# A change to a kernel

A Trainium2 kernel in raw Bass. Each change is traced through the code before it is run; then its result is given, and at the end why.

## The inputs

From the reference program:

~~~python
kernel_name = 'mk_cond_resid_d4_seqx_r4_45e015'
~~~

The reference program's inputs, by name, type and shape:

~~~text
x: float32 [2, 1024, 256]
cond_1024: float32 [2, 256]
L0_cond_W_q: float32 [256, 256]
L0_cond_b_q: float32 [256]
L0_cond_W_kv: float32 [256, 512]
L0_cond_b_kv: float32 [512]
L0_cond_no_op_k: float32 [1, 16, 1, 16]
L0_cond_no_op_v: float32 [1, 16, 1, 16]
L0_cond_W_proj: float32 [256, 256]
L0_cond_b_proj: float32 [256]
L1_cond_router_w: float32 [8, 256]
L1_cond_router_t_w: float32 [8, 256]
L1_cond_router_bias: float32 [8]
L1_cond_sw1: float32 [512, 256]
L1_cond_sw3: float32 [512, 256]
L1_cond_sw2: float32 [256, 512]
L1_cond_rw1: float32 [8, 128, 256]
L1_cond_rw2: float32 [8, 256, 128]
L2_cond_weight_matrix: float32 [512, 256]
L2_cond_W_proj: float32 [256, 256]
L2_cond_b_proj: float32 [256]
L3_cond_Wx: float32 [256, 1024]
L3_cond_Wh: float32 [256, 1024]
L3_cond_b: float32 [1024]
~~~

## The kernel

This version passes the check below. Parts that the changes do not touch are left out, as marked.

~~~python
from contextlib import ExitStack
import concourse.bass as bass
from concourse import mybir
F32 = mybir.dt.float32
ALU = mybir.AluOpType
ACT = mybir.ActivationFunctionType
AX = mybir.AxisListType
PE_ENGINE = mybir.EngineType.PE
P = 128
B, T, D = 2, 1024, 256
C = D // P
HEADS = 16
HS = 512
E = 8
G4 = 4 * D
TOP_K = 2
EPS = 1e-9
U = 8
NB = U * B
BATCHES = T // U
LEAD = 3
READY = 2 * U
J = 4
HC = D // J
GI, GF, GO, GC = 0, 1, 2, 3
# ... lines 26 to 32 stand in the diff
    at = 0
    for name, width in (("cond", C * B), ("b_q", C), ("b_kv", 2 * C), ("no_k", C), ("no_v", C),
                        ("b_proj2", C), ("router", C * E), ("router_t", C * E), ("router_bias", E),
                        ("head", C * HEADS), ("before", E * E), ("ident", P), ("own", NB), ("pick", P),
                        ("sum_tiles", NB), ("mine", 2 * E), ("b_proj", D)):
        SMALL[name] = (at, at + width)
        at += width
    return at
N_SMALL = _pack_small()
def cond_stack_kernel(nc, x, small, wkv, wq, wproj, up, we, down, wproj2, wu, wx, wh, bias_z, y):
    ctx = ExitStack()
    with ctx:
        def sb(name, shape):
            return ctx.enter_context(nc.sbuf_tensor(name, shape, F32))
        def sem(name):
            return ctx.enter_context(nc.semaphore(name))
        small_sb = sb("small_sb", [P, N_SMALL])
        wkv_sb = sb("wkv_sb", [P, C, 2 * D])
        wq_sb = sb("wq_sb", [P, C, D])
        wproj_sb = sb("wproj_sb", [P, C, D])
        up_sb = sb("up_sb", [P, C, J, 4 * P])
        we_sb = sb("we_sb", [P, C, D])
        down_sb = sb("down_sb", [P, C, BLOCKS, P])
        wproj2_sb = sb("wproj2_sb", [P, C, D])
        wu_sb = sb("wu_sb", [P, C, D])
        wx_sb = sb("wx_sb", [P, C, G4])
        wh_sb = sb("wh_sb", [P, C, G4])
        bias_sb = sb("bias_sb", [P, 4, HC])
# ... lines 61 to 63 left out
        cond = part("cond", "p (c b) -> p c b", c=C)
# ... lines 65 to 67 left out
        b_proj2 = part("b_proj2")
        router = part("router", "p (c e) -> p c e", c=C)
        router_t = part("router_t", "p (c e) -> p c e", c=C)
        router_bias = part("router_bias")
        head = part("head", "p (c h) -> p c h", c=C)
        before = part("before", "p (e f) -> p e f", e=E)
# ... lines 74 to 76 left out
        sum_tiles = part("sum_tiles")
        mine = part("mine", "p (i e) -> p i e", e=E)
# ... lines 79 to 86 left out
        value_w = sb("value_w", [P, D])
        route_t = sb("route_t", [P, E])
        u_in = sb("u_in", [P, C, B])
        u_act = sb("u_act", [P, C, B])
        cond_t = sb("cond_t", [P, C, B])
        down_e = sb("down_e", [P, BLOCKS, D])
        x_first = sb("x_first", [P, LEAD, C, NB])
        x_s = sb("x_s", [P, C, NB])
        x_a = sb("x_a", [P, C, NB])
        w1_first = sb("w1_first", [B * HEADS, LEAD * NB])
        own_both = sb("own_both", [P, 2 * NB])
        x1_first = sb("x1_first", [P, C, J, 32])
        fall_both = sb("fall_both", [P, 2, E])
        w1 = sb("w1", [B * HEADS, NB])
        w1_own = sb("w1_own", [P, NB])
        x1 = sb("x1", [P, C, J, 32])
        fall = sb("fall", [P, E])
        one = sb("one", [P, E])
        half = sb("half", [P, 1])
        ratio = sb("ratio", [P, E])
        lead = sb("lead", [P, E, E])
        s_sum = sb("s_sum", [P, E])
        s_all = sb("s_all", [P, E])
        num = sb("num", [P, E])
        rest = sb("rest", [P, E])
        sel = sb("sel", [P, E])
        beats = sb("beats", [P, E, E])
        ties = sb("ties", [P, E, E])
        rank = sb("rank", [P, E])
        top = sb("top", [P, E])
        s_top = sb("s_top", [P, E])
# ... lines 118 to 122 left out
        comb = sb("comb", [P, E])
        comb_b = sb("comb_b", [P, E])
        comb_mine = sb("comb_mine", [P, 2, E])
# ... lines 126 to 131 left out
        hid_t = sb("hid_t", [P, BLOCKS * 32])
        partial = sb("partial", [P, D])
        x3 = sb("x3", [P, C, 2 * NB])
        half_h = sb("half_h", [P, C, NB])
        y_sb = sb("y_sb", [P, C, NB])
        WIN = 2 * U
        h_ring = sb("h_ring", [P, U, C, WIN])
        NCELL = C * B
        f_act = sb("f_act", [P, NCELL])
# ... lines 141 to 156 stand in the diff
        units = bank[5]
        scores_b = bank[5][0:B * HEADS, 0:NB]
        route_b = bank[5][:, 32:32 + E]
        partial_b = bank[7][:, 0:D]
        x3_b = bank[7][:, D:D + C * NB].rearrange("p (c t) -> p c t", c=C)
# ... lines 162 to 167 stand in the diff
                                            "wx", "wh", "bias_z", "x_first")}
        cleared = sem("cleared")
        bank_clear = sem("bank_clear")
        wx_scaled = sem("wx_scaled")
        wh_scaled = sem("wh_scaled")
        kv_made = sem("kv_made")
        kv_out = sem("kv_out")
        diff_made = sem("diff_made")
# ... lines 176 to 179 left out
        value_out = sem("value_out")
        we_ident = sem("we_ident")
        fold_made = sem("fold_made")
        fold_out = sem("fold_out")
        u_made = sem("u_made")
        u_in_out = sem("u_in_out")
        u_out = sem("u_out")
        cond_made = sem("cond_made")
        cond_done = sem("cond_done")
# ... lines 189 to 211 left out
        hid_a_out = sem("hid_a_out")
        hid_s_out = sem("hid_s_out")
        hid_e_out = sem("hid_e_out")
        hid_st = sem("hid_st")
        hid_e0t = sem("hid_e0t")
        hid_e1t = sem("hid_e1t")
        down_made = sem("down_made")
# ... lines 219 to 238 stand in the diff
        cell = sem("cell")
        cell_tanh = sem("cell_tanh")
        hid = sem("hid")
        h_read = sem("h_read")
        y_made = sem("y_made")
        y_stored = sem("y_stored")
        block = ctx.enter_context(nc.Block())
        @block.sync
        def _(sp):
# ... lines 248 to 252 left out
            for name, dst, src in (("wproj", wproj_sb, wproj), ("we", we_sb, we), ("down", down_sb, down),
                                   ("up", up_sb, up), ("wproj2", wproj2_sb, wproj2), ("wu", wu_sb, wu)):
                sp.dma_start(dst[:], src).then_inc(w_in[name], 16)
            sp.dma_start(bias_sb[:], bias_z).then_inc(w_in["bias_z"], 16)
# ... lines 257 to 266 left out
            sp.sem_inc(x_ready, READY + U)
            with sp.Fori(0, BATCHES) as i:
                sp.wait_ge(x1_out, i * U + (READY + U))
                load_a(x[bass.ds(i + LEAD, 1), :, :].rearrange("n p k -> p (n k)"))
                sp.wait_ge(route_made, i * U + (READY + U))
                load_s(x[bass.ds(i + (LEAD + 1), 1), :, :].rearrange("n p k -> p (n k)"))
                sp.wait_ge(xa_in, i * 16 + 32)
                sp.wait_ge(xs_in, i * 16 + 32)
                sp.sem_inc(x_ready, U)
                sp.wait_ge(y_made, i * U + U)
                sp.dma_start(y[bass.ds(i, 1), :, :].rearrange("n p k -> p (n k)"),
                             y_sb[:].rearrange("p c t -> p (c t)")).then_inc(y_stored, 16)
            sp.wait_ge(y_stored, 16 * (BATCHES + 1))
# ... lines 280 to 288 stand in the diff
            pool.memset(w1_own[:, :], 0.0).then_inc(cleared, 1)
            pool.memset(value_w[:, :], 0.0).then_inc(cleared, 1)
            pool.memset(own_both[:, :], 0.0).then_inc(cleared, 1)
            pool.memset(x1_first[:], 0.0).then_inc(cleared, 1)
            pool.memset(x1[:], 0.0).then_inc(cleared, 1)
            pool.memset(route_t[:, :], 0.0).then_inc(cleared, 1)
            pool.memset(h_ring[:, :, :, :], 0.0).then_inc(cleared, 1)
# ... lines 296 to 301 left out
            def add_eight(terms, out, at):
                pool.wait_ge(gate_step, at)
                pool.tensor_tensor(terms[:, :, 0:4], terms[:, :, 0:4], terms[:, :, 4:8], ALU.add).then_inc(gate_step, 1)
                pool.wait_ge(gate_step, at + 1)
                pool.tensor_tensor(terms[:, :, 0:2], terms[:, :, 0:2], terms[:, :, 2:4], ALU.add).then_inc(gate_step, 1)
                pool.wait_ge(gate_step, at + 2)
                pool.tensor_tensor(out, terms[:, :, 0:1], terms[:, :, 1:2], ALU.add).then_inc(gate_step, 1)
            def gates(count, u_tanh):
                rivals = sel[:, :].unsqueeze(1).to_broadcast([P, E, E])
                own_sel = sel[:, :].unsqueeze(2).to_broadcast([P, E, E])
                pool.sem_clear(gate_step)
                pool.wait_ge(fall_out, count)
                pool.tensor_tensor(num[:, :], one[:, :], u_tanh, ALU.add)
# ... lines 315 to 321 left out
                pool.tensor_tensor(rest[:, :], num[:, :], one[:, :], ALU.add).then_inc(s_in, U)
                pool.wait_ge(s_out, count)
                pool.tensor_tensor(sel[:, :], s_all[:, :], router_bias, ALU.add).then_inc(gate_step, 1)
# ... lines 325 to 332 left out
                pool.tensor_tensor(beats[:, :, :], beats[:, :, :], ties[:, :, :], ALU.add).then_inc(gate_step, 1)
# ... lines 334 to 341 left out
                pool.tensor_scalar(den_eps[:, :], den[:, :], EPS, None, ALU.add).then_inc(inv_in, U)
                pool.tensor_scalar(den_ok[:, :], den[:, :], EPS, None, ALU.is_gt).then_inc(gate_step, 1)
                pool.wait_ge(gate_step, 21)
                pool.tensor_scalar(bad[:, :], den_ok[:, :], -1.0 / TOP_K, 1.0 / TOP_K, ALU.mult,
                                   ALU.add).then_inc(gate_step, 1)
                pool.tensor_tensor(s_top[:, :], s_top[:, :], den_ok[:, :].to_broadcast([P, E]),
                                   ALU.mult).then_inc(gate_step, 1)
                pool.wait_ge(gate_step, 23)
                pool.tensor_tensor(comb_b[:, :], top[:, :], bad[:, :].to_broadcast([P, E]),
                                   ALU.mult).then_inc(gate_step, 1)
                pool.wait_ge(inv_out, count)
                pool.tensor_tensor(comb[:, :], s_top[:, :], inv[:, :].to_broadcast([P, E]),
                                   ALU.mult).then_inc(gate_step, 1)
                pool.wait_ge(gate_step, 25)
                pool.tensor_tensor(comb[:, :], comb[:, :], comb_b[:, :], ALU.add).then_inc(gate_step, 1)
                pool.wait_ge(gate_step, 26)
                pool.tensor_tensor(comb_mine[:, :, :], comb[:, :].unsqueeze(1).to_broadcast([P, 2, E]), mine,
# ... lines 359 to 362 left out
                pool.wait_ge(gelu_out, count)
                return pool.tensor_tensor(hid_e[:, :].rearrange("p (e n) -> p e n", e=2), gelu_act[:, :, :],
                                          gate_w[:, :].unsqueeze(2).to_broadcast([P, 2, P]), ALU.mult)
            def move():
                return pool.tensor_copy(x3[:, :, 0:NB], x3[:, :, NB:2 * NB])
            gates(U, fall_both[:, 0, :])
            weigh(U).then_inc(hid_e_out, U)
# ... lines 370 to 376 stand in the diff
                weigh(i * U + (READY + U)).then_inc(hid_e_out, U)
                pool.wait_ge(hid, i * U + (READY + U + 1))
                pool.tensor_tensor(half_h[:].rearrange("p c (u b) -> p u c b", b=B), h_ring[:, :, :, WIN - B:WIN],
                                   half[:, :].unsqueeze(2).unsqueeze(3).to_broadcast([P, U, C, B]),
                                   ALU.mult).then_inc(h_read, U)
                pool.wait_ge(h_read, i * U + (READY + 2 * U))
                pool.wait_ge(y_stored, i * 16 + 16)
                pool.tensor_tensor(y_sb[:, :, :], x3[:, :, 0:NB], half_h[:, :, :], ALU.add).then_inc(y_made, U)
# ... lines 385 to 387 left out
        def _(act):
            act.preload_act_table_set("gelu_and_others")
            def fall_tanh(count):
                act.wait_ge(route_made, count)
                nc.scalar.activation(fall[:, :], route_b, ACT.Tanh, scale=-1.0 / 32).then_inc(fall_out, U)
            def unit_acts(count):
                act.wait_ge(up_made, count)
                nc.scalar.activation(half_act[:, :], units[:, 0:P], ACT.Tanh, scale=0.5)
                nc.scalar.activation(gelu_act[:, :, :].rearrange("p e n -> p (e n)"), units[:, 2 * P:4 * P],
                                     ACT.Gelu).then_inc(gelu_out, U)
            def take_partial(count, up_to):
                act.wait_ge(down_made, count)
                nc.scalar.activation(partial[:, :], partial_b, ACT.Copy).then_inc(partial_out, up_to)
            act.wait_ge(first_scores, 1)
            act.wait_ge(score_out, 2)
            nc.scalar.activation(w1_first[:, :], scores_first_b, ACT.Tanh, bias=score_b[:, 0:1],
                                 scale=0.5).then_inc(first_w1, 1)
            act.wait_ge(route_made, READY)
            nc.scalar.activation(fall_both[:, :, :], route_first_b, ACT.Tanh, scale=-1.0 / 32).then_inc(fall_out, READY)
            def take_fold(k):
                act.wait_ge(fold_made, k + 1)
                nc.scalar.activation(down_e[:, k, :], bank[FOLD[k % len(FOLD)]][:, 0:D], ACT.Copy,
                                     scale=(0.5 if k < KS else 1.0) / (1 + TOP_K)).then_inc(fold_out, 1)
# ... lines 411 to 413 left out
            act.wait_ge(u_in_out, 1)
            nc.scalar.activation(u_act[:, :, :], u_in[:, :, :], ACT.Gelu).then_inc(u_out, 1)
            for k in range(FOLD_1, BLOCKS):
                take_fold(k)
            act.wait_ge(hid_e_out, U)
            unit_acts(2 * U)
            take_partial(READY, READY)
            with act.Fori(READY, READY + T, U) as t:
                for u in range(U):
                    now = act.snap(t + (u + 1))
                    step = slice(u * B, (u + 1) * B)
# ... lines 425 to 436 stand in the diff
                    act.wait_ge(cell, now)
                    nc.scalar.activation(c_tanh, cell_c, ACT.Tanh).then_inc(cell_tanh, 1)
                    if u == 2:
                        take_partial(now, U)
                    elif u == 1:
                        fall_tanh(now)
                        nc.scalar.activation(w1[:, :], scores_b, ACT.Tanh, bias=score_b[:, 0:1],
                                             scale=0.5).then_inc(w1_out, U)
                    elif u == 5:
                        unit_acts(now)
        @block.vector
        def _(dve):
            def pairs(ap):
                return ap.unsqueeze(2).to_broadcast([P, C, B])
# ... lines 451 to 455 left out
            nc.vector.tensor_scalar(h_ring[:, U - 1, :, WIN - B:WIN], cond, 2.0, None, ALU.mult).then_inc(hid, 1)
            dve.wait_ge(kv_made, 1)
            nc.vector.tensor_tensor(kv[:, :, :], bank[0][:, 0:2 * C * B].rearrange("p (m b) -> p m b", b=B),
                                    b_kv.unsqueeze(2).to_broadcast([P, 2 * C, B]), ALU.add).then_inc(kv_out, 1)
            dve.wait_ge(kv_out, 1)
            nc.vector.tensor_tensor(k_diff[:, :, :], kv[:, 0:C, :], pairs(no_k), ALU.subtract).then_inc(diff_made, 1)
            nc.vector.tensor_tensor(v_diff[:, :, :], kv[:, C:2 * C, :], pairs(no_v),
                                    ALU.subtract).then_inc(diff_made, 1)
            dve.wait_ge(diff_made, 2)
            for dst, src in ((k_heads, k_diff), (v_heads, v_diff)):
                for m in range(C):
                    nc.vector.tensor_tensor(dst[:, m, :, :],
                                            head[:, m, :].unsqueeze(1).to_broadcast([P, B, HEADS]),
                                            src[:, m, :].unsqueeze(2).to_broadcast([P, B, HEADS]),
                                            ALU.mult).then_inc(heads_made, 1)
            dve.wait_ge(score_made, 1)
            nc.vector.tensor_copy(score_w[:, :, :].rearrange("p c r -> p (c r)"),
                                  bank[1][:, 0:C * B * HEADS]).then_inc(score_out, 1)
            nc.vector.tensor_scalar(score_b[:, :], bank[2][0:B * HEADS, 0:1], 0.5, None,
                                    ALU.mult).then_inc(score_out, 1)
            def mask(src, done, up_to):
                nc.vector.scalar_tensor_tensor(out=w1_own[0:B * HEADS, :], in0=src, scalar=1.0, in1=own,
                                               op0=ALU.add, op1=ALU.mult).then_inc(done, up_to)
# ... lines 479 to 487 left out
            def attended(dst, attn, src):
                nc.vector.tensor_tensor(dst[:, :, :, 0:NB], attn.unsqueeze(2).to_broadcast([P, C, J, NB]),
                                        src.unsqueeze(2).to_broadcast([P, C, J, NB]), ALU.add).then_inc(x1_out, U)
            def hidden_a(count):
                dve.wait_ge(gelu_out, count)
                nc.vector.scalar_tensor_tensor(out=hid_a[:, :], in0=half_act[:, :], scalar=1.0, in1=units[:, 0:P],
                                               op0=ALU.add, op1=ALU.mult).then_inc(hid_a_out, U)
            def hidden_s(count):
                dve.wait_ge(hid_a_out, count)
                nc.vector.tensor_tensor(hid_s[:, :], hid_a[:, :], units[:, P:2 * P], ALU.mult).then_inc(hid_s_out, U)
            def turn(unit, src, done, up_to):
                nc.vector.transpose(hid_t[:, unit * P:(unit + 1) * P], src).then_inc(done, up_to)
            def layer3(up_to):
                nc.vector.tensor_tensor(x3[:, :, NB:2 * NB].rearrange("p c (u b) -> p c u b", b=B),
# ... lines 502 to 514 stand in the diff
                nc.vector.tensor_tensor(at, at, ident, ALU.add).then_inc(we_ident, 1)
            dve.wait_ge(value_made, 1)
            nc.vector.tensor_copy(value_w[0:B * HEADS, :], bank[3][0:B * HEADS, 0:D]).then_inc(value_out, 1)
            nc.vector.tensor_tensor(value_w[B * HEADS:B * HEADS + 1, :], bank[3][B * HEADS:B * HEADS + 1, 0:D],
                                    b_proj, ALU.add).then_inc(value_out, 1)
            dve.wait_ge(first_w1, 1)
            nc.vector.scalar_tensor_tensor(out=own_both[0:B * HEADS, :].rearrange("p (n t) -> p n t", n=2),
                                           in0=w1_first[:, 0:2 * NB].rearrange("p (n t) -> p n t", n=2), scalar=1.0,
                                           in1=own.unsqueeze(1).to_broadcast([B * HEADS, 2, NB]),
# ... lines 524 to 530 stand in the diff
            attended(x1, attn_first_b[:, :, 1, :], x_first[:, 1, :, :])
            invert_ratio(U)
            invert_s(U)
            hidden_a(U)
            hidden_s(U)
# ... lines 536 to 543 stand in the diff
            dve.wait_ge(w_in["wx"], 16)
            nc.vector.tensor_scalar(wx_sb[:, :, 0:GC * D], wx_sb[:, :, 0:GC * D], 0.5, None,
# ... lines 546 to 553 stand in the diff
            invert_ratio(2 * U)
            dve.wait_ge(w_in["wh"], 16)
            nc.vector.tensor_scalar(wh_sb[:, :, 0:GC * D], wh_sb[:, :, 0:GC * D], 0.25, None,
                                    ALU.mult).then_inc(wh_scaled, 1)
# ... lines 558 to 588 stand in the diff
                        attended(x1, attn_b, x_a[:, :, :])
                    elif u == 2:
                        turn(2, hid_e[:, P:2 * P], hid_e1t, U)
                    elif u == 3:
                        dve.wait_ge(w1_out, now)
                        mask(w1[:, :], own_out, U)
                    elif u == 4:
                        invert_s(now)
                        dve.wait_ge(x3_made, now)
                        dve.wait_ge(moved, now)
                        layer3(U)
                    elif u == 7:
                        hidden_s(now)
                        invert_inv(now)
# ... lines 603 to 612 stand in the diff
                    dve.wait_ge(terms_in, dve.snap(t * 2 + (2 * u + 2)))
                    nc.vector.tensor_tensor_scan(cell_all, addend[:, :], factor, 0.0, ALU.add, ALU.mult).then_inc(cell, 1)
                    if u == 1:
                        dve.wait_ge(hid_e_out, now)
                        turn(1, hid_e[:, 0:P], hid_e0t, U)
                    elif u == 2:
                        invert_ratio(now)
                    elif u == 5:
                        bias_x(U)
# ... lines 622 to 628 stand in the diff
                    if u == 0:
                        dve.wait_ge(h_read, now)
                    nc.vector.scalar_tensor_tensor(out=h_ring[:, u, :, WIN - B:WIN],
                                                   in0=o_act[:, :].rearrange("p (c b) -> p c b", b=B), scalar=1.0,
                                                   in1=c_tanh.rearrange("p (c b) -> p c b", b=B),
                                                   op0=ALU.add, op1=ALU.mult).then_inc(hid, 1)
        @block.tensor
        def _(pe):
# ... lines 637 to 639 left out
            for m in range(2 * C):
                for c in range(C):
                    last = nc.tensor.matmul(bank[0][:, m * B:(m + 1) * B], wkv_sb[:, c, m * P:(m + 1) * P],
                                            cond[:, c, :], start=(c == 0), stop=(c == C - 1))
            last.then_inc(kv_made, 1)
            pe.wait_ge(w_in["wq"], 16)
            pe.wait_ge(heads_made, C)
            for c in range(C):
                for m in range(C):
                    nc.tensor.matmul(bank[1][:, c * B * HEADS:(c + 1) * B * HEADS],
                                     wq_sb[:, m, c * P:(c + 1) * P],
                                     k_heads[:, m, :, :].rearrange("p b h -> p (b h)"),
                                     start=(m == 0), stop=(m == C - 1))
            for m in range(C):
                last = nc.tensor.matmul(bank[2][0:B * HEADS, 0:1], k_heads[:, m, :, :].rearrange("p b h -> p (b h)"),
                                        b_q[:, m:m + 1], start=(m == 0), stop=(m == C - 1))
            last.then_inc(score_made, 1)
            def scores():
                for c in range(C):
# ... lines 659 to 671 stand in the diff
                for j in range(J):
                    last = nc.tensor.matmul(units[32 * j:32 * (j + 1), :], src[:, c, 0, :], up_sb[:, c, j, :],
                                            start=(c == 0), stop=(c == C - 1), skip_group_check=True)
                return last
            def tile_mm(j, lhs, rhs, first):
                return nc.tensor.matmul(partial_b[32 * j:32 * j + NB, :], lhs, rhs, start=first, stop=False,
                                        skip_group_check=True)
            def stream_mm(src):
                for c in range(C):
                    last = tile_mm(c, src[:, c, 0, 0:NB], we_sb[:, c, :], True)
                return last
            def down_mm(unit):
                for k in range(KS):
                    blk = unit * KS + k
                    last = tile_mm((3, 0, 1, 2)[k], hid_t[:, blk * 32:blk * 32 + NB], down_e[:, blk, :],
                                   unit == 0 and k in (0, KS - 1))
# ... lines 688 to 710 stand in the diff
            for m in range(C):
                nc.tensor.matmul(bank[3][0:B * HEADS, 0:D], v_heads[:, m, :, :].rearrange("p b h -> p (b h)"),
                                 wproj_sb[:, m, :], start=(m == 0), stop=(m == C - 1), skip_group_check=True)
            for m in range(C):
                last = nc.tensor.matmul(bank[3][B * HEADS:B * HEADS + 1, 0:D], no_v[:, m:m + 1], wproj_sb[:, m, :],
# ... lines 716 to 722 stand in the diff
            pe.wait_ge(score_out, 1)
            for c in range(C):
                last = nc.tensor.matmul(scores_first_b.rearrange("p (n t) -> p n t", n=LEAD),
                                        score_w[:, c, :], x_first[:, :, c, :], start=(c == 0), stop=(c == C - 1))
            last.then_inc(first_scores, 1)
            pe.wait_ge(value_out, 2)
            pe.wait_ge(own_first, 1)
            attend(attn_first_b, own_both[:, :].rearrange("p (n t) -> p n t", n=2)).then_inc(attn_made, 1)
            pe.wait_ge(value_out, 3)
# ... lines 732 to 735 left out
            def fold(k):
                if k >= len(FOLD):
                    pe.wait_ge(fold_out, k - len(FOLD) + 1)
                for c in range(C):
                    last = nc.tensor.matmul(bank[FOLD[k % len(FOLD)]][:, 0:D], down_sb[:, c, k, :], we_sb[:, c, :],
                                            start=(c == 0), stop=(c == C - 1))
                last.then_inc(fold_made, 1)
# ... lines 743 to 745 left out
                fold(k)
            pe.wait_ge(w_in["up"], 16)
            pe.wait_ge(fall_out, READY)
            for c in range(C):
                last = up_mm(c, x1_first)
            last.then_inc(up_made, U)
            stream_mm(x1_first).then_inc(stream_made, READY)
# ... lines 753 to 759 stand in the diff
            for k in range(FOLD_1, FOLD_2):
                fold(k)
            pe.wait_ge(hid_s_out, U)
            for c in range(C):
                last = up_mm(c, x1)
            last.then_inc(up_made, U)
            pe.wait_ge(w_in["wu"], 16)
# ... lines 767 to 773 stand in the diff
                fold(k)
            pe.wait_ge(hid_e1t, READY)
            pe.wait_ge(fold_out, BLOCKS)
            for unit in range(UNITS):
                last = down_mm(unit)
            last.then_inc(down_made, READY)
            pe.wait_ge(partial_out, READY)
            sum_mm().then_inc(x3_made, READY)
# ... lines 782 to 792 stand in the diff
            def recur_row(z, g, row, prev):
                for c in range(C):
                    for j in range(J):
                        last = nc.tensor.matmul(z[32 * j:32 * j + row + B, :],
                                                h_ring[:, prev, c, WIN - B - row:WIN], wh_v[:, c, g, j, :],
                                                start=False, stop=(c == C - 1), skip_group_check=True)
                return last
            def recur_column(z, g, row, prev):
                for m in range(C):
                    for c in range(C):
                        for j in range(J):
                            last = nc.tensor.matmul(by_row(z)[32 * j:32 * (j + 1), m, row:row + B],
                                                    wh_v[:, c, g, j, 32 * m:32 * (m + 1)],
                                                    h_ring[:, prev, c, WIN - B:WIN],
                                                    start=False, stop=(c == C - 1), skip_group_check=True)
                return last
            with nc.Fori(READY, READY + T, U, engines=(PE_ENGINE,), head_slot={PE_ENGINE: 0}) as t:
                for u in range(U):
# ... lines 811 to 821 stand in the diff
                        stream_mm(x1)
                        down_mm(0).then_inc(stream_made, U)
                    elif u == 1:
                        pe.wait_ge(x1_out, now)
                        pe.wait_ge(x_ready, now)
                        scores()
                        route(route_b, x1)
                    elif u == 2:
# ... lines 830 to 833 left out
                    elif u == 3:
                        pe.wait_ge(partial_out, now)
                        sum_mm()
                        pe.wait_ge(own_out, now)
                        attend(attn_b, w1_own[:, :]).then_inc(x3_made, U)
                    elif u == 4:
                        up_mm(0, x1)
# ... lines 841 to 854 stand in the diff
    import concourse.bacc as bacc
    from concourse.bass_utils import run_bass_kernel_spmd
    a = {k: np.asarray(v) for k, v in inputs.items()}
    def fold_rows(w):
        n = w.shape[1]
        return w.reshape(4, 2, 32, n).transpose(0, 2, 1, 3).reshape(P, C, n)
    def fold_cols(w):
        n = w.shape[0]
        return w.reshape(n, 4, 2, 32).transpose(0, 2, 1, 3).reshape(n, D)
# ... lines 864 to 872 left out
    heads = (np.arange(D)[:, None] // (D // HEADS) == np.arange(HEADS)[None, :]).astype(f)
    before = (np.arange(E)[None, :] < np.arange(E)[:, None]).astype(f).reshape(1, E * E)
    rows = np.arange(P)
    experts = np.arange(E)
    mine = np.stack([experts[None, :] == 2 * (rows[:, None] // 32) + e for e in range(2)], axis=1)
    parts = {
        "cond": fold_rows(a["cond_1024"].T),
# ... lines 880 to 884 left out
        "b_proj2": vector(a["L2_cond_b_proj"]),
        "router": fold_rows(a["L1_cond_router_w"].T),
        "router_t": fold_rows(a["L1_cond_router_t_w"].T),
        "router_bias": np.broadcast_to(a["L1_cond_router_bias"][None, :], (P, E)),
        "head": plain_rows(heads),
        "before": np.broadcast_to(before, (P, E * E)),
        "ident": np.eye(P, dtype=f),
        "own": on_rows(0.5 * (np.arange(B * HEADS)[:, None] // HEADS == np.arange(NB)[None, :] % B).astype(f)),
        "pick": on_rows((np.arange(B)[:, None] == rows[None, :] % B).astype(f)),
        "sum_tiles": (rows[:, None] % 32 == np.arange(NB)[None, :]).astype(f),
# ... lines 895 to 897 left out
    ups = [np.concatenate([sw1[j * P:(j + 1) * P], sw3[j * P:(j + 1) * P], rw1[2 * j], rw1[2 * j + 1]])
           for j in range(J)]
    ups = fold_rows(np.concatenate(ups).T).reshape(P, C, J, 4 * P)
    sw2 = a["L1_cond_sw2"].reshape(D, J, 1, KS, 32)
    rw2 = a["L1_cond_rw2"].reshape(J, 2, D, KS, 32).transpose(2, 0, 1, 3, 4)
    downs = np.concatenate([sw2, rw2], axis=2).transpose(0, 2, 3, 1, 4).reshape(D, BLOCKS * P)
    downs = fold_rows(downs).reshape(P, C, BLOCKS, P)
    xs = a["x"].reshape(B, BATCHES, U, 4, 2, 32).transpose(1, 3, 5, 4, 2, 0).reshape(BATCHES, P, C * NB)
    arrays = {
        "x": np.concatenate([xs, np.zeros((LEAD + 1, P, C * NB), f)]),
# ... lines 908 to 912 left out
        "we": fold_rows(fold_cols(a["L2_cond_weight_matrix"][D:])),
        "down": downs,
        "wproj2": fold_rows(a["L2_cond_W_proj"]),
        "wu": plain_rows(fold_cols(a["L2_cond_weight_matrix"][:D])),
        "wx": fold_rows(a["L3_cond_Wx"]),
        "wh": fold_rows(a["L3_cond_Wh"]),
        "bias_z": np.repeat(a["L3_cond_b"].reshape(4, J, HC).transpose(1, 0, 2), 32, axis=0),
# ... lines 920 to 926 left out
    args.append(nc.dram_tensor("out_y", (BATCHES, P, C * NB), F32, kind="ExternalOutput").ap())
# ... lines 928 to 930 left out
    return np.ascontiguousarray(
        y.reshape(BATCHES, 4, 32, C, U, B).transpose(5, 0, 4, 1, 3, 2).reshape(B, T, D))
~~~

## The check

Each version is built for the chip and then run in the instruction-level simulator with its race detector on. The run must end, and the outputs must be finite and agree with the reference within bounds. A version can fail by a data race, a semaphore race, a deadlock, NaN or inf, wrong values, a read of memory that it has not written, or a refusal by the build. The simulator fills memory that was never written with NaN and refuses most reads of bytes that still belong to an earlier tile.

## Change 1, to the kernel above

~~~diff
--- before.py
+++ after.py
@@ -26,7 +26,7 @@
 UNITS = 3
 KS = P // 32
 BLOCKS = UNITS * KS
-FOLD = (0, 1, 2, 3)
+FOLD = (0, 1, 2, 3, 4)
 FOLD_1, FOLD_2 = 3, 7
 SMALL = {}
 def _pack_small():
@@ -141,16 +141,22 @@
         o_act = sb("o_act", [P, NCELL])
         addend = sb("addend", [P, 4 * NCELL])
         keep_out = addend[:, :].rearrange("p (q k) -> p q k", k=4)[:, :, 3]
-        bank = [ctx.enter_context(nc.psum_tensor(f"bank{n}", [P, 512], F32)) for n in range(8)]
-        z_f, z_i = bank[0][:, 0:HC], bank[1][:, 0:HC]
+        BANK = 512
+        psum = ctx.enter_context(nc.psum_tensor("psum", [P, 8 * BANK], F32))
+        bank = [psum[:, n * BANK:(n + 1) * BANK] for n in range(8)]
+        z_f, z_i = bank[0][:, 0:HC], bank[3][:, 0:HC]
         t_f = bank[6][:, 4 * HC:5 * HC]
-        t_i = bank[1][:, HC:2 * HC]
-        z_x = bank[2][:, HC:3 * HC]
-        z_c, z_o = bank[2][:, 0:HC], bank[3][:, 0:HC]
+        z_x = bank[2][:, 0:4 * HC].rearrange("p (g m) -> p g m", g=4)
+        z_o = bank[1][:, 0:HC]
+        T_I, Z_C = 3 * BANK + HC, 4 * BANK
+        t_i, z_c = psum[:, T_I:T_I + HC], psum[:, Z_C:Z_C + HC]
+        i_and_c = psum[:, T_I:T_I + 2 * (Z_C - T_I)].rearrange("p (g k) -> p g k", g=2)[:, :, 0:HC]
+        i_and_c = i_and_c.rearrange("p g (c r) -> p g c r", r=32)
         def by_row(ap):
             return ap.rearrange("p (c r) -> p c r", r=32)
         factor = bank[4][:, HC:HC + 4 * NCELL]
         factor_q = factor.rearrange("p (q k) -> p q k", k=4)
+        i_and_c_out = factor_q[:, :, 1:3].rearrange("p q g -> p g q")
         c_tanh = bank[4][:, 2 * HC:2 * HC + NCELL]
         cell_all = bank[6][:, 0:4 * NCELL]
         cell_c = cell_all.rearrange("p (q k) -> p q k", k=4)[:, :, 3]
@@ -162,6 +168,9 @@
         attn_b = bank[7][:, D + C * NB:D + 2 * C * NB].rearrange("p (c t) -> p c t", c=C)
         scores_first_b = bank[6][0:B * HEADS, 64:64 + LEAD * NB]
         attn_first_b = bank[6][:, 128:128 + 2 * C * NB].rearrange("p (c n t) -> p c n t", c=C, n=2)
+        route_t_b = bank[7][0:B, 448:448 + E]
+        u_b = bank[7][:, 456:456 + C * B].rearrange("p (c b) -> p c b", b=B)
+        cond_b = bank[7][:, 464:464 + C * B].rearrange("p (c b) -> p c b", b=B)
         route_first_b = bank[5][:, 64:64 + 2 * E].rearrange("p (n e) -> p n e", n=2)
         small_in = sem("small_in")
         w_in = {n: sem(f"{n}_in") for n in ("wkv", "wq", "wproj", "up", "we", "down", "wproj2", "wu",
@@ -219,20 +228,18 @@
         partial_out = sem("partial_out")
         x3_made = sem("x3_made")
         x3_out = sem("x3_out")
-        z_ready = sem("z_ready")
         moved = sem("moved")
         bias_scaled = sem("bias_scaled")
-        f_bias = sem("f_bias")
-        i_bias = sem("i_bias")
         x_bias = sem("x_bias")
+        f_based = sem("f_based")
+        i_based = sem("i_based")
         x_injected = sem("x_injected")
         x_turned = sem("x_turned")
         f_made = sem("f_made")
         i_made = sem("i_made")
-        c_made = sem("c_made")
         o_made = sem("o_made")
         f_turned = sem("f_turned")
-        i_turned = sem("i_turned")
+        i_and_c_in = sem("i_and_c_in")
         a_f = sem("a_f")
         terms_set = sem("terms_set")
         terms_in = sem("terms_in")
@@ -280,9 +287,10 @@
         @block.gpsimd
         def _(pool):
             pool.sem_inc(y_stored, 16)
-            for s in (f_made, i_made, c_made, o_made, f_turned, i_turned, a_f, cell, cell_tanh, hid, x_turned):
+            for s in (f_made, i_made, o_made, f_turned, a_f, cell, cell_tanh, hid, x_turned, i_based):
                 pool.sem_inc(s, READY)
             pool.sem_inc(terms_in, 2 * READY)
+            pool.sem_inc(i_and_c_in, 2 * READY)
             pool.sem_inc(own_out, READY)
             pool.sem_inc(w1_out, READY)
             pool.sem_inc(h_read, READY + U)
@@ -370,7 +378,7 @@
             gates(2 * U, fall_both[:, 1, :])
             pool.wait_ge(hid_e1t, READY)
             weigh(2 * U).then_inc(hid_e_out, 2 * U)
-            pool.wait_ge(z_ready, 1)
+            pool.wait_ge(x_injected, READY)
             move().then_inc(moved, READY + U)
             with pool.Fori(0, BATCHES) as i:
                 gates(i * U + (READY + U), fall[:, :])
@@ -425,12 +433,9 @@
                     act.wait_ge(f_turned, now)
                     nc.scalar.activation(f_act[:, :].rearrange("p (c b) -> p c b", b=B),
                                          by_row(t_f)[:, :, step], ACT.Tanh).then_inc(a_f, 1)
-                    act.wait_ge(c_made, now)
-                    nc.scalar.activation(factor_q[:, :, 2].rearrange("p (c b) -> p c b", b=B),
-                                         by_row(z_c)[:, :, step], ACT.Tanh)
-                    act.wait_ge(i_turned, now)
-                    nc.scalar.activation(factor_q[:, :, 1].rearrange("p (c b) -> p c b", b=B),
-                                         by_row(t_i)[:, :, step], ACT.Tanh).then_inc(terms_in, 1)
+                    act.wait_ge(i_and_c_in, act.snap(t * 2 + (2 * u + 2)))
+                    nc.scalar.activation(i_and_c_out.rearrange("p g (c b) -> p g c b", b=B),
+                                         i_and_c[:, :, :, step], ACT.Tanh).then_inc(terms_in, 1)
                     act.wait_ge(o_made, now)
                     nc.scalar.activation(o_act[:, :].rearrange("p (c b) -> p c b", b=B),
                                          by_row(z_o)[:, :, step], ACT.Tanh)
@@ -502,13 +507,10 @@
                                         x3_b.rearrange("p c (u b) -> p c u b", b=B),
                                         cond_t[:, :, :].unsqueeze(2).to_broadcast([P, C, U, B]),
                                         ALU.add).then_inc(x3_out, up_to)
-            def bias_f(up_to):
-                nc.vector.tensor_copy(z_f, bias_sb[:, GF, :]).then_inc(f_bias, up_to)
-            def bias_i(up_to):
-                nc.vector.tensor_copy(z_i, bias_sb[:, GI, :]).then_inc(i_bias, up_to)
             def bias_x(up_to):
-                nc.vector.tensor_copy(z_x.rearrange("p (g m) -> p g m", g=2),
-                                      bias_sb[:, GO:GC + 1, :]).then_inc(x_bias, up_to)
+                nc.vector.tensor_copy(z_x, bias_sb[:, :, :]).then_inc(x_bias, up_to)
+            def base_f(up_to):
+                nc.vector.tensor_copy(z_f, z_x[:, GF, :]).then_inc(f_based, up_to)
             dve.wait_ge(w_in["we"], 16)
             for c in range(C):
                 at = we_sb[:, c, c * P:(c + 1) * P]
@@ -524,7 +526,7 @@
                                            op0=ALU.add, op1=ALU.mult).then_inc(own_first, 1)
             mask(w1_first[:, 2 * NB:3 * NB], own_first, 1)
             dve.wait_ge(value_made, 2)
-            nc.vector.tensor_copy(route_t[0:B, :], bank[4][0:B, 0:E]).then_inc(value_out, 1)
+            nc.vector.tensor_copy(route_t[0:B, :], route_t_b).then_inc(value_out, 1)
             dve.wait_ge(w_in["x_first"], 16)
             dve.wait_ge(attn_made, 1)
             attended(x1_first, attn_first_b[:, :, 0, :], x_first[:, 0, :, :])
@@ -536,8 +538,7 @@
             dve.wait_ge(hid_s_out, U)
             turn(0, hid_s[:, :], hid_st, READY)
             dve.wait_ge(u_made, 1)
-            nc.vector.tensor_tensor(u_in[:, :, :], bank[4][:, 64:64 + C * B].rearrange("p (m b) -> p m b", b=B),
-                                    pairs(b_proj2), ALU.add).then_inc(u_in_out, 1)
+            nc.vector.tensor_tensor(u_in[:, :, :], u_b, pairs(b_proj2), ALU.add).then_inc(u_in_out, 1)
             dve.wait_ge(w_in["bias_z"], 16)
             nc.vector.tensor_scalar(bias_sb[:, 0:GC, :], bias_sb[:, 0:GC, :], 0.5, None,
                                     ALU.mult).then_inc(bias_scaled, 1)
@@ -546,8 +547,7 @@
                                     ALU.mult).then_inc(wx_scaled, 1)
             invert_inv(U)
             dve.wait_ge(cond_made, 1)
-            nc.vector.tensor_copy(cond_t[:, :, :], bank[4][:, D:D + C * B].rearrange("p (c b) -> p c b", b=B)
-                                  ).then_inc(cond_done, 1)
+            nc.vector.tensor_copy(cond_t[:, :, :], cond_b).then_inc(cond_done, 1)
             dve.wait_ge(hid_e_out, U)
             turn(1, hid_e[:, 0:P], hid_e0t, READY)
             turn(2, hid_e[:, P:2 * P], hid_e1t, READY)
@@ -558,31 +558,31 @@
             nc.vector.tensor_scalar(wh_sb[:, :, GC * D:], wh_sb[:, :, GC * D:], 0.5, None,
                                     ALU.mult).then_inc(wh_scaled, 1)
             invert_s(2 * U)
+            hidden_a(2 * U)
+            hidden_s(2 * U)
+            dve.wait_ge(fold_out, BLOCKS)
             dve.wait_ge(terms_set, 1)
             nc.vector.memset(factor, 0.0).then_inc(terms_set, 1)
             dve.wait_ge(terms_set, 2)
             nc.vector.memset(factor_q[:, :, 3], 0.5).then_inc(terms_set, 1)
-            hidden_a(2 * U)
-            hidden_s(2 * U)
-            dve.wait_ge(fold_out, BLOCKS)
             dve.wait_ge(bias_scaled, 1)
             bias_x(READY)
-            bias_f(READY)
-            bias_i(READY)
             dve.wait_ge(x3_made, READY)
             dve.wait_ge(cond_done, 1)
             layer3(READY)
             dve.wait_ge(hid_s_out, 2 * U)
             turn(0, hid_s[:, :], hid_st, U)
             invert_inv(2 * U)
+            dve.wait_ge(x_injected, READY)
+            base_f(READY + U)
             dve.wait_ge(terms_set, 3)
             with dve.Fori(READY, READY + T, U) as t:
                 for u in range(U):
                     now = dve.snap(t + (u + 1))
                     if u == 0:
-                        dve.wait_ge(x_injected, now)
-                        nc.vector.transpose(z_c, z_x[:, HC:2 * HC])
-                        nc.vector.transpose(z_o, z_x[:, 0:HC]).then_inc(x_turned, U)
+                        nc.vector.tensor_copy(z_i, z_x[:, GI, :]).then_inc(i_based, U)
+                        nc.vector.transpose(z_c, z_x[:, GC, :])
+                        nc.vector.transpose(z_o, z_x[:, GO, :]).then_inc(x_turned, U)
                     elif u == 1:
                         dve.wait_ge(x_ready, now)
                         dve.wait_ge(stream_made, now)
@@ -603,10 +603,11 @@
                     dve.wait_ge(f_made, now)
                     nc.vector.transpose(t_f, z_f).then_inc(f_turned, 1)
                     dve.wait_ge(i_made, now)
-                    nc.vector.transpose(t_i, z_i).then_inc(i_turned, 1)
+                    nc.vector.transpose(t_i, z_i).then_inc(i_and_c_in, 1)
                     if u == 7:
                         dve.wait_ge(f_turned, now)
-                        bias_f(U)
+                        dve.wait_ge(x_injected, now)
+                        base_f(U)
                     dve.wait_ge(a_f, now)
                     nc.vector.scalar_tensor_tensor(out=keep_out, in0=f_act[:, :], scalar=1.0, in1=cell_c,
                                                    op0=ALU.add, op1=ALU.mult).then_inc(terms_in, 1)
@@ -622,7 +623,6 @@
                     elif u == 6:
                         hidden_a(now)
                     elif u == 7:
-                        bias_i(U)
                         dve.wait_ge(hid_s_out, now)
                         turn(0, hid_s[:, :], hid_st, U)
                     dve.wait_ge(cell_tanh, now)
@@ -659,13 +659,16 @@
                     nc.tensor.matmul(scores_b, score_w[:, c, :], x_s[:, c, :], start=(c == 0), stop=(c == C - 1))
             def attend(attn, weights):
                 for c in range(C):
-                    last = nc.tensor.matmul(attn[:, c], value_w[:, c * P:(c + 1) * P], weights,
-                                            start=True, stop=True)
+                    for j in range(J):
+                        last = nc.tensor.matmul(attn[32 * j:32 * (j + 1), c],
+                                                value_w[:, c * P + 32 * j:c * P + 32 * (j + 1)], weights,
+                                                start=True, stop=True, skip_group_check=True)
                 return last
             def route(out, src):
                 for c in range(C):
-                    nc.tensor.matmul(out, src[:, c, :, :].rearrange("p j n -> p (j n)"), router[:, c, :],
-                                     start=(c == 0), stop=False, skip_group_check=True)
+                    for j in range(J):
+                        nc.tensor.matmul(out[32 * j:32 * (j + 1), :], src[:, c, j, :], router[:, c, :],
+                                         start=(c == 0), stop=False, skip_group_check=True)
                 nc.tensor.matmul(out, pick, route_t[:, :], start=False, stop=True,
                                  skip_group_check=True).then_inc(route_made, U)
             def up_mm(c, src):
@@ -688,23 +691,18 @@
                 return last
             def sum_mm():
                 for c in range(C):
-                    last = nc.tensor.matmul(x3_b[:, c, :], partial[:, c * P:(c + 1) * P], sum_tiles,
-                                            start=True, stop=True)
+                    for j in range(J):
+                        last = nc.tensor.matmul(x3_b[32 * j:32 * (j + 1), c, :],
+                                                partial[:, c * P + 32 * j:c * P + 32 * (j + 1)], sum_tiles,
+                                                start=True, stop=True, skip_group_check=True)
                 return last
             wh_v = wh_sb[:, :, :].rearrange("p c (g j m) -> p c g j m", g=4, j=J)
             wx_v = wx_sb[:, :, :].rearrange("p c (g j m) -> p c g j m", g=4, j=J)
-            def inject(z, g):
+            def inject():
                 for c in range(C):
                     for j in range(J):
-                        last = nc.tensor.matmul(z[32 * j:32 * j + NB, :], x3[:, c, NB:2 * NB], wx_v[:, c, g, j, :],
-                                                start=False, stop=False, skip_group_check=True)
-                return last
-            def inject_x():
-                for c in range(C):
-                    for j in range(J):
-                        last = nc.tensor.matmul(z_x[32 * j:32 * j + NB, :].rearrange("p (g m) -> p g m", g=2),
-                                                x3[:, c, NB:2 * NB], wx_v[:, c, GO:GC + 1, j, :],
-                                                start=False, stop=False, skip_group_check=True)
+                        last = nc.tensor.matmul(z_x[32 * j:32 * j + NB, :, :], x3[:, c, NB:2 * NB], wx_v[:, c, :, j, :],
+                                                start=False, stop=(c == C - 1), skip_group_check=True)
                 return last
             pe.wait_ge(w_in["wproj"], 16)
             pe.wait_ge(heads_made, 2 * C)
@@ -716,7 +714,7 @@
                                         start=(m == 0), stop=(m == C - 1), skip_group_check=True)
             last.then_inc(value_made, 1)
             for c in range(C):
-                last = nc.tensor.matmul(bank[4][0:B, 0:E], cond[:, c, :], router_t[:, c, :],
+                last = nc.tensor.matmul(route_t_b, cond[:, c, :], router_t[:, c, :],
                                         start=(c == 0), stop=(c == C - 1))
             last.then_inc(value_made, 1)
             pe.wait_ge(w_in["x_first"], 16)
@@ -753,7 +751,7 @@
             pe.wait_ge(w_in["wproj2"], 16)
             for m in range(C):
                 for c in range(C):
-                    last = nc.tensor.matmul(bank[4][:, 64 + m * B:64 + (m + 1) * B],
+                    last = nc.tensor.matmul(u_b[:, m, :],
                                             wproj2_sb[:, c, m * P:(m + 1) * P],
                                             cond[:, c, :], start=(c == 0), stop=(c == C - 1))
             last.then_inc(u_made, 1)
@@ -767,7 +765,7 @@
             pe.wait_ge(u_out, 1)
             for c in range(C):
                 for m in range(C):
-                    last = nc.tensor.matmul(bank[4][:, D + c * B:D + (c + 1) * B], wu_sb[:, m, c * P:(c + 1) * P],
+                    last = nc.tensor.matmul(cond_b[:, c, :], wu_sb[:, m, c * P:(c + 1) * P],
                                             u_act[:, m, :], start=(m == 0), stop=(m == C - 1))
             last.then_inc(cond_made, 1)
             for k in range(FOLD_2, BLOCKS):
@@ -782,11 +780,7 @@
             pe.wait_ge(wx_scaled, 1)
             pe.wait_ge(x3_out, READY)
             pe.wait_ge(x_bias, READY)
-            inject_x().then_inc(x_injected, READY + U)
-            pe.wait_ge(f_bias, READY)
-            inject(z_f, GF)
-            pe.wait_ge(i_bias, READY)
-            inject(z_i, GI).then_inc(z_ready, 1)
+            inject().then_inc(x_injected, READY)
             pe.wait_ge(own_first, 2)
             attend(attn_b, w1_own[:, :])
             pe.wait_ge(wh_scaled, 2)
@@ -811,11 +805,15 @@
                     prev = (u - 1) % U
                     now = pe.snap(t + (u + 1))
                     pe.wait_ge(hid, now)
+                    if u == 0:
+                        pe.wait_ge(f_based, now)
                     recur_row(z_f, GF, u * B, prev).then_inc(f_made, 1)
+                    if u == 0:
+                        pe.wait_ge(i_based, now)
                     recur_row(z_i, GI, u * B, prev).then_inc(i_made, 1)
                     if u == 0:
                         pe.wait_ge(x_turned, now)
-                    recur_column(z_c, GC, u * B, prev).then_inc(c_made, 1)
+                    recur_column(z_c, GC, u * B, prev).then_inc(i_and_c_in, 1)
                     recur_column(z_o, GO, u * B, prev).then_inc(o_made, 1)
                     if u == 0:
                         pe.wait_ge(hid_st, now)
@@ -841,14 +839,8 @@
                     elif u == 5:
                         up_mm(1, x1).then_inc(up_made, U)
                     elif u == 6:
-                        pe.wait_ge(terms_in, pe.snap(t * 2 + (2 * u + 2)))
                         pe.wait_ge(x_bias, now)
-                        inject_x().then_inc(x_injected, U)
-                    elif u == 7:
-                        pe.wait_ge(f_bias, now)
-                        inject(z_f, GF)
-                        pe.wait_ge(i_bias, now)
-                        inject(z_i, GI)
+                        inject().then_inc(x_injected, U)
 _INS = ("x", "small", "wkv", "wq", "wproj", "up", "we", "down", "wproj2", "wu", "wx", "wh", "bias_z")
 def kernel(**inputs):
     import numpy as np
~~~

### Trace

1. Hunks in the diff's order.
 - FOLD gains bank 4.
 - PSUM becomes one tensor. z_i and t_i are in bank 3, z_o in bank 1, z_x is bank 2 columns 0:256, z_c is in bank 4, and i_and_c spans banks 3 and 4.
 - route_t_b, u_b and cond_b are placed in bank 7 at columns 448, 456 and 464.
 - Semaphores: z_ready, f_bias, i_bias, c_made and i_turned go. f_based, i_based and i_and_c_in come.
 - Pool: new initial increments, and the move waits on x_injected.
 - Scalar: one Tanh replaces the i and c pair.
 - Vector: bias_x copies four gates, base_f copies from z_x, the three bank 7 reads use the new names, the factor memsets move after fold_out, and the loop copies z_i at u 0 and z_f at u 7.
 - Tensor: attend, route and sum_mm are split by j. A single inject fills z_x. The small products write bank 7. The loop waits change.

2. Addresses. HC is 64 and BANK is 512. T_I = 1536 + 64 = 1600 and Z_C = 2048, so the group width is 448. The slice `[:, :, 0:HC]` gives 1600:1664 and 2048:2112, exactly t_i and z_c. factor is bank 4 columns 64:80 and c_tanh is 128:132, so both are clear of z_c. The Tanh input has free dims (g 2, c 2, b 2), and its output has the same. The output is fp32 inside bank 4. The address arithmetic holds.

3. Fold with five banks. `fold(k)` waits for fold_out k-4 when k is at least 5, and fold 5 reuses bank 0 after fold 0 is taken. Does anything else still live in bank 4? The factor memsets now follow `dve.wait_ge(fold_out, BLOCKS)`. The route, u and cond products have left. Fold 3 in bank 3 follows `pe.wait_ge(value_out, 3)`, so the value copies are done. The bank is free at each use.

4. Written bits for the recurrence. recur_row and recur_column use start=False onto Vector-written bases, which needs set bits. The folds write columns 0:256 on all partitions of banks 0 to 4. That covers z_f, z_i, z_x, z_c and z_o. inject also adds over set bits in bank 2. These sums accumulate.

5. Loop semaphores, with READY = 16 and U = 8.
 - f_based is 24 after the prologue. The first wait is 17. At t = 24 the wait is 25, and base_f at u 7 has brought it to 32.
 - i_based starts at 16. The Vector copy makes it 24 before the wait for 17 passes.
 - i_and_c_in starts at 32. Step one waits for 34, which needs one Tensor and one Vector increment. Neither side can supply two, since Tensor's next step needs hid, which follows cell_tanh.
 - x_injected is 16 before the loop. The inject at u 6 takes it to 24, and Vector at u 7 waits for 24.
 - At u 6 the wait is x_bias 23. bias_x at u 5 has made 24, and it follows layer3 on Vector.
 The last trip has the same offsets, so no deadlock appears.

6. Collisions in the loop. Can Tensor write z_c in bank 4 while Scalar or Vector uses factor or c_tanh there? Tensor writes z_c only after `pe.wait_ge(hid, now)`, which follows the last c_tanh read. The Tanh and the scan wait for z_c through i_and_c_in and terms_in. Bank 3: Scalar reads t_i after i_and_c_in, and Tensor's next z_i write is after hid. Bank 2: base_f reads after x_injected, and inject follows x_bias. No overlap is seen.

7. Bank 7 collisions in the prologue. route_t_b is read before value_out 3. u_b is read before u_in_out, then u_out, which the cond product waits for. cond_b is copied before Vector's turn that raises hid_e1t, which down_mm waits for. Engine ordering closes these.

8. Bank 7 bits are another matter. Which groups are open when the small products arrive? In program order Tensor runs `stream_mm(x1_first).then_inc(stream_made, READY)`, which calls tile_mm with first=True for c = 0 and 1. It therefore puts the stream term into partial_b, bank 7 columns 0:256, at partitions 0:16 and 32:48. The group stays open. down_mm later uses tiles (3, 0, 1, 2) with first only when `unit == 0 and k in (0, KS - 1)`, that is tiles 3 and 2. Tiles 0 and 1 must add onto the stream.

9. Between the two stands the u product: `nc.tensor.matmul(u_b[:, m, :], ... start=(c == 0)`. Its output is now bank 7 columns 456:460, all 128 partitions. The Trainium skill's PSUM page states that a first matmul clears the bits of the whole 2 KiB bank on every quadrant it writes, leaving the data. So m = 0, c = 0 clears the bits of columns 0:256 on quadrants 0 and 1. The cond product's start flags clear them again. Both formerly targeted bank 4.

10. Following to down_mm in the prologue: unit 0, k = 1 writes tile 0 with start=False onto clear bits and overwrites. k = 2 does the same to tile 1. Units 1 and 2 then add to that result. The stream term, x1 through we_sb with the identity added, is gone from both tiles. take_partial and sum_mm carry the loss into x3_b, layer3 into x3, inject into z_x, and the output adds x3 directly. All bytes were written, so values stay finite. The ordering is all on Tensor, so the loss occurs on every schedule.

11. Does any unseen line between restore it? The hidden lines at 743 to 745 precede the stream, while the code from the stream through u, folds, cond and down_mm is otherwise shown. Nothing rewrites the stream.

12. Remaining places. Within the loop the stream and down_mm(0) are at u 0. scores and route at u 1 use bank 5, and sum_mm and attend come at u 3 after partial_out, so later batches keep their sums. Splitting attend, route and sum_mm by j gives 32-partition outputs at 0, 32, 64 and 96 with full contraction. route's first matmul per quadrant has start, and the pick product then adds to all four. Each is legal.

13. Weighing: no race, hang or illegal operand was found. The certain fault is the cleared bits in bank 7, which drop the stream (residual) term of the first batch and also disturb the recurrent state after it. The forecast is finite output that disagrees with the reference.

Verdict before the run: it gives wrong values (chance of passing: 5 in 100).

### Result

The version passed the check.

## Why change 1 passed

A near version failed with a data race:

~~~text
PsumBankConflict: PSUM bank conflict (core 0): DVE WRITE(psum) and the earlier PE WRITE(psum) both use PSUM bank 4, partitions 0-31, and nothing orders them: the earlier instruction is PE instruction #94 and engine DVE is only synchronized with PE instructions through #88.
Prior Instruction I-893 :  PE Matmult out=[dt.float32@psum_set+2048:[[4096, 128], [1, 256]]] in=[dt.float32@we_sb_set+256:[[512, 128], [1, 256]], dt.float32@down_sb_set+2688:[[3072, 128], [1, 128]]] start_tensor_calc=False stop_tensor_calc=True tile_size=(128, 128) tile_position=(0, 0)  update:S[fold_made]++1
[cut]
~~~

From that version to this one:

~~~diff
--- before.py
+++ after.py
@@ -145,9 +145,9 @@
         psum = ctx.enter_context(nc.psum_tensor("psum", [P, 8 * BANK], F32))
         bank = [psum[:, n * BANK:(n + 1) * BANK] for n in range(8)]
-        z_f, z_i = bank[0][:, 0:HC], bank[1][:, 0:HC]
+        z_f, z_i = bank[0][:, 0:HC], bank[3][:, 0:HC]
         t_f = bank[6][:, 4 * HC:5 * HC]
         z_x = bank[2][:, 0:4 * HC].rearrange("p (g m) -> p g m", g=4)
-        z_o = bank[3][:, 0:HC]
-        T_I, Z_C = BANK + HC, 4 * BANK
+        z_o = bank[1][:, 0:HC]
+        T_I, Z_C = 3 * BANK + HC, 4 * BANK
         t_i, z_c = psum[:, T_I:T_I + HC], psum[:, Z_C:Z_C + HC]
         i_and_c = psum[:, T_I:T_I + 2 * (Z_C - T_I)].rearrange("p (g k) -> p g k", g=2)[:, :, 0:HC]
@@ -559,11 +559,11 @@
                                     ALU.mult).then_inc(wh_scaled, 1)
             invert_s(2 * U)
+            hidden_a(2 * U)
+            hidden_s(2 * U)
+            dve.wait_ge(fold_out, BLOCKS)
             dve.wait_ge(terms_set, 1)
             nc.vector.memset(factor, 0.0).then_inc(terms_set, 1)
             dve.wait_ge(terms_set, 2)
             nc.vector.memset(factor_q[:, :, 3], 0.5).then_inc(terms_set, 1)
-            hidden_a(2 * U)
-            hidden_s(2 * U)
-            dve.wait_ge(fold_out, BLOCKS)
             dve.wait_ge(bias_scaled, 1)
             bias_x(READY)
~~~

The ordering risk is bank 4, which now holds folds, `factor` and `z_c`. In this version `dve.wait_ge(fold_out, BLOCKS)` stands before `nc.vector.memset(factor, 0.0)`, so Scalar has copied out all twelve folds before Vector writes there.

The near version put both `factor` memsets before that wait. Its message names a fold matmul: `psum_set+2048` is 4 × 512, the start of bank 4. `down_sb_set+2688` is 1536 + 9 × 128, so c = 1, k = 9, and 9 % 5 = 4. The Vector write is likely the first `factor` memset. The deciding rule is the message's: same bank and partitions, with nothing ordering the two. The first hunk only moves `z_i`, `t_i` and `z_o` between banks 1 and 3.

A numeric risk remains. `stream_mm(x1_first)` leaves a partial sum in bank 7, and the u and cond products then use `start=(c == 0)` and `start=(m == 0)` in that bank. By the skill page, these clear bits across the bank, and `down_mm` would overwrite the stream term. The pass does not show this. Likely the bounds hide an error in the first batch. The bounds are not printed. On a chip: not run.

The trace in hindsight. Steps 8 to 10 produced the wrong forecast. "So m = 0, c = 0 clears the bits of columns 0:256 on quadrants 0 and 1" follows the skill page, and the printed order supports it. The unchecked assumption was that the checker applies that whole-bank clear and that its bounds catch one damaged batch of 128. The pass does not tell which of the two assumptions failed, so it does not show that the run and the page's rule disagree. The pass refutes the forecast of the check's result, but not the chip concern. No printed kernel line would have settled which rule the simulator uses; knowledge of the checker was needed.

Step 3 was right to stop at "The factor memsets now follow `dve.wait_ge(fold_out, BLOCKS)`". In the near version that wait stood after the memsets, and that version failed. Steps 5 to 7 recount correctly. Step 13's word "certain" was too strong for a check whose handling of the bits was not printed.

To carry over. When a fold ring gains a PSUM bank, check that every other engine's reads and writes in that bank are ordered against the ring's folds and evacuations there. When small products move into a bank with an open accumulation group, compare their start flags with the whole-bank clear rule, and keep the chip's rule apart from a forecast of the simulator.
